# A change to a kernel

A Trainium2 kernel in raw Bass. Each change is traced through the code before it is run; then its result is given, and at the end why.

## The inputs

From the reference program:

~~~python
kernel_name = 'mk_recurrent_d2_jaxref_r8_dc5f8d'
~~~

The reference program's inputs, by name, type and shape:

~~~text
L0_attn_x: float32 [2, 1024, 128]
L0_attn_WQ: float32 [128, 128]
L0_attn_WK: float32 [128, 128]
L0_attn_WV: float32 [128, 128]
L0_attn_WO: float32 [128, 128]
L0_ffn_gate: float32 [128, 8]
L0_ffn_experts_w1: float32 [8, 128, 512]
L0_ffn_experts_w2: float32 [8, 512, 128]
L0_ffn_experts_w3: float32 [8, 128, 512]
L1_attn_W_omega: float32 [128, 128]
L1_attn_b_omega: float32 [128]
L1_attn_log_scale: float32 [128]
L1_attn_ln_gamma: float32 [512]
L1_attn_ln_beta: float32 [512]
L1_attn_W1: float32 [256, 512]
L1_attn_b1: float32 [256]
L1_attn_W2: float32 [128, 256]
L1_attn_b2: float32 [128]
L1_ffn_router_w: float32 [128, 8]
L1_ffn_w0_kernel: float32 [8, 128, 688]
L1_ffn_w1_kernel: float32 [8, 128, 688]
L1_ffn_wo_kernel: float32 [8, 688, 128]
~~~

## The kernel

This version passes the check below. Parts that the changes do not touch are left out, as marked.

~~~python
from contextlib import ExitStack
import numpy as np
import concourse.bass as bass
from concourse import mybir
ALU = mybir.AluOpType
ACT = mybir.ActivationFunctionType
F32 = mybir.dt.float32
BF16 = mybir.dt.bfloat16
I32 = mybir.dt.int32
I16 = mybir.dt.int16
AX_X = mybir.AxisListType.X
P = 128
B, S, D = 2, 1024, 128
T = B * S
NT = T // P
H, DK = 16, 8
HG = 4
NG = B * (H // HG)
QT = S // P
E = 8
I0 = 512
NB0 = 2 * T // P + E - 1
XB0, YB0 = 8, 4
# ... lines 24 to 29 left out
HT = 6
# ... lines 31 to 34 left out
ROW = D + 2
BIG = 3.0e38
# ... lines 37 to 57 left out
def exp_steps(stage):
    half, kt = STAGES[stage]
    heads = [heads_of(j, 512 - max(0, P * kt - 512 * half)) for j in range(HG)]
    return [("exp", stage, h) for h in heads if h]
def max_steps(g, i):
    steps = []
    for j in range(HG):
        for half in range(2 if i >= QT // 2 else 1):
            heads = heads_of(j, min(512, (i + 1) * P - 512 * half))
# ... lines 67 to 69 left out
def exp_units(stages):
    return sum(len(exp_steps(r)) for r in range(stages))
EXP_UNITS = exp_units(NS)
TALL = 96
# ... lines 74 to 76 left out
SCATTER_AT, SCATTER_EVERY = 3 * EXP_UNITS + 20, 3
EXPERTS_AT = (6, 3)
MIDDLE = {2: [("attn_turn", 0)], 4: [("attn_turn", 1)], 7: [("attn_out", 0)], 9: [("attn_out", 1)],
# ... lines 80 to 86 stand in the diff
    def count(step):
        steps.append(step)
        for d in due:
            d[0] -= 1
        while due and due[0][0] <= 0:
            steps.append(due.pop(0)[1])
    for g in range(NG):
        for half in range(2):
            for i in MAX_TILES[half]:
# ... lines 96 to 102 stand in the diff
def routing_step(k, pair):
    turn, rest = divmod(EXP_UNITS * (k - 1) + pair, 2)
    if k < 1 or not rest:
        return []
    if turn < CHOICE_STEPS:
        return [("choice",)]
    if turn == CHOICE_STEPS + 1:
        return [("counts",)]
    return [("position",)] if CHOICE_STEPS + 2 <= turn < CHOICE_STEPS + 2 + POSITION_STEPS else []
def all_plans():
    stream = maxima_stream()
    place = [0, 0]
    def maxima(upto):
        part = []
# ... lines 117 to 129 left out
    for k in range(NG + 1):
        plan = []
        pair = 0
        for r in range(NS):
# ... lines 134 to 153 left out
            if (k, r) == EXPERTS_AT:
                plan.append(("experts0",))
# ... lines 156 to 158 left out
def value_steps(k, r):
# ... lines 160 to 162 left out
        return [("pv", k - 1, NS - 2), ("pv", k - 1, NS - 1), ("evac", k - 1, 1)] if k > 0 else []
    if k == NG:
# ... lines 165 to 170 stand in the diff
    out_t = out.rearrange("b (n p) d -> p (b n) d", p=P)
    qscr = nc.dram_tensor("q_parts", (P, 3, T), BF16, kind="Internal").ap()
    kscr = nc.dram_tensor("k_parts", (P, 3, 3, T), BF16, kind="Internal").ap()
    xs0 = nc.dram_tensor("slots0", (NB0 * P, ROW), F32, kind="Internal").ap()
    dest1 = nc.dram_tensor("dest1", (SLOTS1 + 2 * T, 1), I32, kind="Internal").ap()
    ys = [nc.dram_tensor("results0", (2 * T + NB0 * P, D), F32, kind="Internal").ap(),
          nc.dram_tensor("results1", (2 * T + SLOTS1, D), F32, kind="Internal").ap()]
    with ExitStack() as ctx:
# ... lines 179 to 185 left out
        ident_b, upper_b, before_b, ones_b = (bc[:, i, :] for i in range(4))
# ... lines 187 to 189 left out
        rows = [sb("rows_a", [P, NT, ROW]), sb("rows_b", [P, NT, ROW])]
# ... lines 191 to 201 left out
        posn = sb("posn", [P, 2, NT], I32)
# ... lines 203 to 207 left out
        def region(at, words, dt=F32):
            a = arena[:, at:at + words]
            return a if dt is F32 else a.bitcast(dt)
        QK = region(0, 12288, BF16).rearrange("p (s j o t) -> p s j o t", s=3, j=HG, o=2)
# ... lines 212 to 217 left out
        stacked = region(22784, 1024, BF16).rearrange("p (w t) -> p w t", w=2)
        spread_w = region(23808, HG * KR, BF16).rearrange("p (w j r) -> p w j r", w=2, j=HG)
# ... lines 220 to 226 stand in the diff
        mpart = sb("mpart", [P, 32, 2])
        msm = sb("msm", [P, 4, 32])
# ... lines 229 to 236 left out
        yb0 = region(o, YB0 * ROW).rearrange("p (s c) -> p s c", s=YB0); o += YB0 * ROW
# ... lines 238 to 274 left out
        banks = ctx.enter_context(nc.psum_tensor("banks", [P, 8, 512], F32))
# ... lines 276 to 279 left out
        ring_m = [banks[:, 3 + i, :] for i in range(4)]
        O = banks[:, 7, :]
# ... lines 282 to 288 stand in the diff
            rb_sb h1_ps h1_pre h1_act h2_ps s1_done out_done dve_chain route_op gates_exp gates_d v_ones
            r_done p2_done mem_set zero_o x2_done wg_ps wg_done el_done sqrt_in sqrt_out
            y1_done disp_ps disp_sb oh_ready dest_in sin_done u1_ps g1_ps hid1_done act1_done gate_zero tail_zero xn1_ready refined full_sb r1_done rem1_done sum_in aT0_sb xT0_sb ld_vecs ld_iota"""
        Z = {n: sem(n) for n in names.split()}
        mrow_in = [sem(f"mrow_in{i}") for i in range(2)]
# ... lines 294 to 297 left out
        yb_out = [sem(f"yb_out{i}") for i in range(YB0)]
# ... lines 299 to 316 left out
        def _(sp):
            for b in range(B):
                sp.dma_start(x_in[:, QT * b:QT * b + QT, :], x_t[:, QT * b:QT * b + QT, :]).then_inc(ld_x[b], 16)
# ... lines 320 to 342 left out
            def load_group(g):
                b, hq = divmod(g, H // HG)
                slot = g % 3
                if g < 3 or g == H // HG:
                    sp.wait_ge(qk_store[b], 64)
                if g >= 3:
                    sp.wait_ge(Z["e_ready"], EXP_UNITS * (g - 2))
                sp.dma_start(QK[0:KR, slot, :, 1, :],
                             bass.AP(kscr.tensor, HG * hq * KR * T + b * S,
                                     [[T, KR], [KR * T, HG], [1, S]])).then_inc(slot_in[slot], 16)
                for j in range(HG):
                    sp.dma_start(QK[0:KR, slot, j, 0, :],
                                 bass.AP(qscr.tensor, (HG * hq + j) * DK * 3 * T + b * S,
                                         [[T, 3 * DK], [0, 3], [1, S]])).then_inc(slot_in[slot], 16)
            def load_block(c, j):
                sp.dma_start(xb0[:, c, :], xs0[bass.ds(j * P, P), :]).then_inc(xb_in[c], 16)
            store_parts(0)
            load_group(1)
            def first_blocks():
                sp.wait_ge(Z["scattered"], 16 * 2 * NT)
# ... lines 363 to 372 left out
            def load_results():
                sp.wait_ge(Z["y_done"], NB0)
                for c in range(YB0):
                    sp.wait_ge(yb_out[c], 16 * ((NB0 - c + YB0 - 1) // YB0))
# ... lines 377 to 381 left out
            for g in range(NG):
                if g == EXPERTS_AT[0] + 1:
# ... lines 384 to 389 left out
                    sp.dma_start(iota, bass.AP(pos_rows.tensor, 2 * S, [[0, P], [1, C1]])).then_inc(Z["ld_iota"], 16)
                    first_blocks()
                    later_blocks()
                if g == 0:
# ... lines 394 to 402 stand in the diff
                        store_parts(1)
                if 2 <= g + 2 < NG:
                    load_group(g + 2)
                if g == 0:
                    sp.dma_start(xs0, pad_rows).then_inc(Z["pads_in"], 16)
                    sp.wait_ge(Z["half_ready"], 1)
                    sp.wait_ge(Z["xn_ready"], 1)
                    sp.dma_start(rows[1][:, :, 0:D], xn).then_inc(Z["rows_ready"], 16)
# ... lines 411 to 424 left out
            sp.dma_start(pscale, bass.AP(pos_rows.tensor, 0, [[0, P], [1, S]])).then_inc(Z["ld_L1"], 16)
            sp.dma_start(rpos, bass.AP(pos_rows.tensor, S, [[0, P], [1, S]])).then_inc(Z["ld_L1"], 16)
            sp.wait_ge(Z["pv_done"], NG * NS)
# ... lines 428 to 430 left out
            sp.dma_start(b2_sb, bass.AP(b2.tensor, 0, [[0, P], [1, D]])).then_inc(Z["ld_L1"], 16)
# ... lines 432 to 444 left out
            for e in range(E):
                load_expert(e)
                if e == 5:
                    sp.wait_ge(Z["scattered"], 16 * 4 * NT)
# ... lines 449 to 451 left out
            for c in range(2):
                tiles = slice(8 * c, 8 * c + 8)
# ... lines 454 to 459 left out
        @block.gpsimd
# ... lines 461 to 473 stand in the diff
                    for n in range(NT):
                        pool.wait_ge(Z["hid1_done"], 6 + 3 * (NT * a + n) // 4)
                        pool.indirect_dma_start(dest1, bass.IndirectOffsetOnAxis(ap=posn[:, a, n:n + 1], axis=0),
                                                idt[:, NT * a + n:NT * a + n + 1], None).then_inc(Z["scattered"], 16)
            pool.wait_ge(ld_x[1], 16)
            pool.wait_ge(Z["refined"], 1)
            for n in range(QT, NT):
                ins = pool.tensor_scalar(xn[:, n, :], x_in[:, n, :], mv[:, n, 0:1], rstd[:, 2, n:n + 1], ALU.subtract, ALU.mult)
            ins.then_inc(Z["xn_ready"], 1)
            def second_part(s):
# ... lines 484 to 486 left out
                pool.tensor_tensor(rem1[:, s, :], rem1[:, s, :], first, ALU.subtract).then_inc(Z["r1_done"], 1)
            def third_part(s):
                pool.wait_ge(Z["r1_done"], s + 1)
                pool.wait_ge(Z["p2_done"], s + 5)
# ... lines 491 to 514 stand in the diff
                pool.memset(ew[s][2][0:P - TW, 5, :], 0.0)
            pool.wait_ge(Z["disp_ps"], G1)
# ... lines 517 to 521 left out
            for e in range(E):
                pool.wait_ge(Z["y1_done"], e + 1)
                for m in range(4):
                    pool.indirect_dma_start(
# ... lines 526 to 528 left out
        def _(act):
# ... lines 530 to 533 left out
            def sqrt0_of(b):
                act.wait_ge(Z["sqrt0_in"], b + 1)
                act.activation(rstd[:, 1, QT * b:QT * b + QT], rstd[:, 0, QT * b:QT * b + QT], ACT.Sqrt).then_inc(Z["sqrt0_out"], 1)
# ... lines 537 to 542 left out
            def across_copy(c, ps):
                act.wait_ge(Z["xT_ps"], c + 1)
                act.copy(xnT[:, 512 * c:512 * c + 512], ps).then_inc(Z["xT_sb"], 1)
            def values_copy(c, ps):
                act.wait_ge(Z["v_ps"], c + 1)
                act.copy(V[:, 4 * c:4 * c + 4, :, 0:DK], ps.rearrange("p (n h d) -> p n h d", n=4, h=H)).then_inc(Z["v_sb"], 1)
# ... lines 549 to 552 left out
            for c in range(2):
                cols = slice(512 * c, 512 * c + 512)
                for v in (2 * c, 2 * c + 1):
                    part = (parts_q, parts_k)[v % 2]
                    act.wait_ge(Z["proj_ps"], v + 1)
                    act.copy(part[:, 0, cols], psE[:, v % 2, 0:512]).then_inc(Z["p1_done"], 1)
                if c == 0:
                    across_copy(1, psM[:, 0, :])
                for v in (2 * c, 2 * c + 1):
                    part = (parts_q, parts_k)[v % 2]
                    act.wait_ge(Z["r_done"], v + 1)
                    act.copy(part[:, 1, cols], rem[:, v % 2, :]).then_inc(Z["p2_done"], 1)
# ... lines 565 to 570 left out
            for u in range(0, 4 * HG, 2):
                spread_out(act.copy, u).then_inc(Z["sel_a"], 1)
            for c in range(2, 4):
                across_copy(c, banks[:, 2 * c, :])
            for c in range(2, 4):
                for v in (2 * c, 2 * c + 1):
                    act.wait_ge(Z["proj_ps"], v + 1)
                    act.copy(rem1[:, v - 4, :], banks[:, 1 + v % 2, :]).then_inc(Z["full_sb"], 1)
                    act.copy(parts1[v % 2][:, 0, 512 * (c - 2):512 * (c - 2) + 512], banks[:, 1 + v % 2, :]).then_inc(Z["p1_done"], 1)
                values_copy(c, banks[:, 0, :])
                for v in (2 * c, 2 * c + 1):
                    act.wait_ge(Z["r1_done"], v - 3)
                    act.copy(parts1[v % 2][:, 1, 512 * (c - 2):512 * (c - 2) + 512], rem1[:, v - 4, :]).then_inc(Z["p2_done"], 1)
            def x_copy(c, j):
# ... lines 585 to 587 left out
                act.copy(xT0[:, c % 2, :], turned_in).then_inc(Z["a_sb"], 1)
# ... lines 589 to 594 left out
            def gather_w3(c, j):
# ... lines 596 to 599 left out
                act.copy(w_now[:, c % 2, 1, :], w3_sb[:, bass.ds(e * 512, 512)]).then_inc(Z["w3_now"], 1)
            def experts0():
                act.wait_ge(Z["ld_moe0"], 48)
                act.wait_ge(Z["blkpos_ready"], 1)
                gather_w3(0, 0)
                x_copy(0, 0)
                for j in range(2):
                    gather_w3(j + 1, j + 1)
                    silu(j, j)
                    x_copy(j + 1, j + 1)
                with act.Fori(0, (NB0 - 3) // 2) as i:
                    for c in range(2):
                        gather_w3(c + 1, 2 * i + c + 3)
                        silu(c, 2 * i + c + 2)
                        x_copy(c + 1, 2 * i + c + 3)
                silu(0, NB0 - 1)
            def route_exp(b):
                half = rt[:, 1, QT * b:QT * b + QT, :]
                act.wait_ge(Z["gates_d"], 2 + b)
                act.activation(half, half, ACT.Exp).then_inc(Z["gates_exp"], 1)
            def dispatched(g):
                act.wait_ge(Z["disp_ps"], g + 1)
                ps = banks[:, g, :] if g < G1 // 2 else psM[:, g % 2, :]
                act.copy(XT1[:, :, g, :], ps.rearrange("p (e c) -> p e c", e=E)).then_inc(Z["disp_sb"], 1)
            def gate_half(times, c):
                act.wait_ge(Z["f_done"], 2 * times + c + 1)
# ... lines 626 to 634 stand in the diff
                        act.wait_ge(Z["e_ready"], e + 1)
                        if r >= 4:
                            act.wait_ge(Z["pv_done"], r - 3)
                        act.activation(Pr[:, r % 4, heads[0]:heads[-1] + 1, 0:n],
                                       ring_e[e % 3][:, 0:len(heads) * n].rearrange("p (j c) -> p j c", j=len(heads)), ACT.Exp,
                                       scale=SCALE).then_inc(Z["e_free"], 1)
                        e += 1
                    elif step[0] == "counts":
                        act.wait_ge(Z["gates_d"], 1)
                        act.activation(rs[:, 3, :], rs[:, 2, :], ACT.Exp).then_inc(Z["gates_exp"], 1)
                    elif step[0] == "evac":
# ... lines 646 to 652 stand in the diff
                    elif step[0] == "gate":
                        gate_half(0, step[1])
# ... lines 655 to 659 left out
            for c in range(2, 4):
                act.wait_ge(Z["aT_ps"], c - 1)
                act.copy(attnT[:, 512 * c:512 * c + 512], psM[:, c % 2, :]).then_inc(Z["aT_sb"], 1)
# ... lines 663 to 665 left out
            for c in range(2, 4):
                act.wait_ge(Z["xT_ps"], 3 + c)
                act.copy(xnT[:, 512 * c:512 * c + 512], psM[:, c % 2, :]).then_inc(Z["xT_sb"], 1)
# ... lines 669 to 678 left out
            for e in range(E):
                for k in range(HT):
# ... lines 681 to 697 left out
                    elif (e, k) == (7, 1):
                        act.wait_ge(Z["sum_ps"], 1)
                        act.copy(sums[:, 0, :], psO[:, 0:512]).then_inc(Z["sum_sb"], 1)
            act.wait_ge(Z["sum_ps"], 2)
            act.copy(sums[:, 1, :], psO[:, 512:1024]).then_inc(Z["sum_sb"], 1)
            sqrt_of(2)
            for c in range(4):
                act.wait_ge(Z["rb_ps"], c + 1)
                act.copy(cosT[:, 512 * c:512 * c + 512], psO[:, 512 * (c % 2):512 * (c % 2) + 512]).then_inc(Z["rb_sb"], 1)
# ... lines 707 to 715 left out
        def _(dve):
# ... lines 717 to 769 left out
            R = [rt[:, i, :, :] for i in range(11)]
# ... lines 771 to 805 left out
            for c in range(2):
                cols = slice(512 * c, 512 * c + 512)
                for v in (2 * c, 2 * c + 1):
                    part = (parts_q, parts_k)[v % 2]
# ... lines 810 to 815 left out
                for v in (2 * c, 2 * c + 1):
                    part = (parts_q, parts_k)[v % 2]
# ... lines 818 to 898 left out
                yield dve.tensor_copy(posn[:, 1, :], r_[7]).then_inc(Z["routed"], 1)
# ... lines 900 to 927 left out
            def experts0():
                dve.wait_ge(Z["ld_moe0"], 48)
                dve.wait_ge(Z["e_ready"], EXP_UNITS * EXPERTS_AT[0])
                dve.wait_ge(Z["blkpos_ready"], 1)
                gather_w1(0, 0)
                gather_w1(1, 1)
                hidden(0, 0)
                for j in range(YB0):
                    gather_w1(j + 2, j + 2)
                    hidden(j + 1, j + 1)
                    result(j, j, 0)
                with dve.Fori(0, XLOOPS) as i:
                    for c in range(YB0, YB0 + XB0):
                        gather_w1(c + 2, XB0 * i + c + 2)
                        hidden(c + 1, XB0 * i + c + 1)
                        result(c, XB0 * i + c, XB0 // YB0 * i + c // YB0)
                for j in range(XB0 * XLOOPS + YB0, NB0):
                    if j + 2 < NB0:
                        gather_w1(j + 2, j + 2)
                    if j + 1 < NB0:
                        hidden(j + 1, j + 1)
                    result(j, j, j // YB0)
# ... lines 950 to 962 left out
            def route_max(b):
                R, r_, _ = halves(b)
                link(dve.tensor_reduce(r_[0], R[0], AX_X, ALU.max))
                dve.tensor_tensor(R[1], R[0], over_experts(r_[0]), ALU.subtract).then_inc(Z["gates_d"], 1)
            def route_choice(b):
# ... lines 968 to 975 left out
                dve.sem_inc(Z["selb_ready"], 1)
                link(dve.scalar_tensor_tensor(R[3], chosen[0], 0.0, chosen[1], ALU.is_equal, ALU.mult))
            def route_places(b, ps, read):
                R, _, chosen = halves(b)
# ... lines 980 to 985 left out
                dve.sem_inc(read, 1)
                link(dve.scalar_tensor_tensor(R[10], R[6], 1.0, R[3], ALU.add, ALU.mult))
                link(dve.tensor_tensor(R[4], R[4], R[10], ALU.add))
            def one_hot(g, dst):
                dve.tensor_tensor(dst.rearrange("p i (e c) -> p i e c", e=E),
                                  iota.unsqueeze(1).unsqueeze(1).to_broadcast([P, 2, E, C1]),
# ... lines 992 to 998 stand in the diff
            for k in range(-1, NG + 1):
                for step in PLANS[k]:
                    if step[0] == "p1":
                        _, g, heads, i, half = step
# ... lines 1003 to 1013 stand in the diff
                        unit += 1
                    elif step[0] == "logits":
                        c = step[1]
                        ps = unit_ready()
                        dve.tensor_copy(rt[:, 0, 4 * c:4 * c + 4, :], ps[:, 0:4 * E].rearrange("p (n e) -> p n e", e=E)).then_inc(Z["lg_sb"], 1)
                        dve.wait_ge(Z["lg_sb"], c + 1)
                        dve.sem_inc(Z["m_free"], 1)
                        unit += 1
# ... lines 1022 to 1025 left out
                    elif step[0] == "counts":
                        ps = unit_ready()
# ... lines 1028 to 1030 left out
                        dve.sem_inc(Z["m_free"], 1)
                        unit += 1
# ... lines 1033 to 1060 stand in the diff
                                          ps[:, :, :, 0:DK], rc[:, :, :].unsqueeze(3).to_broadcast([P, 4, HG, DK]),
                                          ALU.mult).then_inc(Z["m_free"], 1)
                        unit += 1
                    elif step[0] == "experts0":
                        experts0()
                    elif step[0] == "combine":
                        combine(ld_y[step[1]], 32, step[1])
                    elif step[0] == "attn_turn":
                        c = step[1]
                        dve.tensor_copy(attnT0[:, 512 * c:512 * c + 512], unit_ready()).then_inc(Z["aT0_sb"], 1)
                        dve.wait_ge(Z["aT0_sb"], c + 1)
                        dve.sem_inc(Z["m_free"], 1)
                        unit += 1
                    elif step[0] == "attn_out":
                        c = step[1]
                        dve.tensor_copy(s_sb[:, 4 * c:4 * c + 4, :], unit_ready().rearrange("p (n d) -> p n d", d=D)).then_inc(Z["m_free"], 1)
# ... lines 1077 to 1083 stand in the diff
                        (norm_moments, norm_rows)[step[1]](0)
                    elif step[0] == "x_turn":
                        c = step[1]
                        dve.tensor_copy(xnT[:, 512 * c:512 * c + 512], unit_ready()).then_inc(Z["xT0_sb"], 1)
                        dve.wait_ge(Z["xT0_sb"], c + 1)
                        dve.sem_inc(Z["m_free"], 1)
                        unit += 1
                    elif step[0] == "logits1":
# ... lines 1092 to 1098 stand in the diff
                    elif step[0] == "route_places":
                        route_places(0, unit_ready(), Z["m_free"])
                        unit += 1
# ... lines 1102 to 1105 left out
            for c in range(2, 4):
                tiles = slice(4 * c, 4 * c + 4)
# ... lines 1108 to 1114 left out
            dve.tensor_copy(R[0][:, QT:NT, :], psE[:, 0, 0:QT * E].rearrange("p (n e) -> p n e", e=E)).then_inc(Z["lg_sb"], 1)
# ... lines 1116 to 1151 left out
                dve.tensor_copy(posn[:, a, :], r_[2 + a]).then_inc(Z["routed"], 1)
# ... lines 1153 to 1249 left out
            def hidden1(s, e, k):
# ... lines 1251 to 1255 left out
                at = 0 if k == HT - 1 else 512
# ... lines 1257 to 1313 left out
        def _(pe):
# ... lines 1315 to 1347 left out
            def counts(l, n, ps):
# ... lines 1349 to 1352 left out
            def places1(b, ps):
# ... lines 1354 to 1357 left out
                part = tiles.rearrange("p a (g i) e -> p a i g e", i=2)
# ... lines 1359 to 1374 left out
            for u in range(4 * HG):
# ... lines 1376 to 1379 left out
                    pe.wait_ge(Z["sel_d" if u % 2 else "sel_a"], u // 2 - 1)
                pe.matmul(banks[0:KR, SPREAD_BANK[u % 4], :], spread_w[0:3 * HG * DK, w, j, :],
# ... lines 1382 to 1388 stand in the diff
                if not isinstance(j, int) or j >= 1:
                    pe.wait_ge(Z["a_sb"], j)
                pe.transpose(turned_in, xb0[:, c % XB0, 0:D], ident).then_inc(Z["a_ps"], 1)
            expert = [pe.alloc_register(f"expert{c}") for c in range(4)]
            def read_expert(c, j):
                pe.reg_load(expert[c % 4], blk_e[0:1, bass.ds(j, 1)])
# ... lines 1395 to 1415 left out
            def experts0():
                pe.wait_ge(Z["ld_moe0"], 48)
                pe.wait_ge(Z["blkpos_ready"], 1)
                read_expert(0, 0)
                turn_in(0, 0, 1)
                for j in range(3):
                    up(j, j)
                    turn_in(j + 1, j + 1, 1)
                    if j >= 1:
                        down(j - 1, j - 1)
                with pe.Fori(0, XLOOPS) as i:
                    for c in range(3, 3 + XB0):
                        up(c, XB0 * i + c)
                        turn_in(c + 1, XB0 * i + c + 1, i + (c + 1) // XB0 + 1)
                        down(c - 1, XB0 * i + c - 1)
                for j in range(XB0 * XLOOPS + 3, NB0):
                    up(j, j, last=j == NB0 - 1)
                    if j + 1 < NB0:
                        turn_in(j + 1, j + 1, (j + 1) // XB0 + 1)
                    down(j - 1, j - 1)
                down(NB0 - 1, NB0 - 1)
            unit = 0
            e = 0
# ... lines 1439 to 1445 stand in the diff
                for step in PLANS[k]:
                    if step[0] == "exp":
                        _, stage, heads = step
                        half, kt = STAGES[stage]
                        q, slot = max(P * kt, 512 * half), k % 3
                        n = 512 * half + 512 - q
                        if e == 0:
                            pe.wait_ge(Z["v_sb"], 4)
# ... lines 1454 to 1460 stand in the diff
                            ins = pe.matmul(ring_e[e % 3][:, at * n:at * n + n], QK[:, slot, j, 1, P * kt:P * kt + P],
                                            QK[:, slot, j, 0, q:q + n], start=True, stop=kt // 4 != half)
                            if kt // 4 == half:
                                ins = pe.matmul(ring_e[e % 3][:, at * n:at * n + P], upper_b, ident_b, start=False, stop=True)
                        ins.then_inc(Z["e_ready"], 1)
                        e += 1
                    elif step[0] == "p1":
                        _, g, heads, i, half = step
                        slot = g % 3
                        if g > loaded:
                            if g > 0:
                                pe.wait_ge(slot_in[slot], 16 * (HG + 1) * (g // 3 + (slot > 0)))
                            loaded = g
                        if g == 0 and half == 0:
                            pe.wait_ge(Z["sel_a"], 2 * (heads[-1] + 1))
                            pe.wait_ge(Z["sel_d"], 2 * (heads[-1] + 1))
                            if unit in (1, 3):
                                pe.wait_ge(Z["xT_sb"], 3 + unit // 2)
                        n = min(512, (i + 1) * P - 512 * half)
# ... lines 1480 to 1488 stand in the diff
                        v = step[1]
                        pe.wait_ge(Z["xT_sb"], v // 2 + 1)
# ... lines 1491 to 1502 left out
                    elif step[0] == "logits":
# ... lines 1504 to 1508 left out
                        ins.then_inc(Z["m_ready"], 1)
                        unit += 1
                    elif step[0] == "counts":
                        ps = unit_free()
                        counts(0, 128, ps)
                        pe.wait_ge(Z["pre_ps"], 1)
                        pe.sem_inc(Z["m_ready"], 1)
                        unit += 1
                    elif step[0] == "maxrow":
                        _, g, half = step
# ... lines 1519 to 1527 stand in the diff
                        _, g, stage = step
                        half, kt = STAGES[stage]
                        b, hq = divmod(g, H // HG)
                        q, r = max(P * kt - 512 * half, 0), NS * g + stage
                        pe.wait_ge(Z["e_free"], EXP_UNITS * g + exp_units(stage + 1))
                        if kt == 0 and r > 0:
                            pe.wait_ge(Z["o_evac"], 2 * g + half)
                        elif kt == 0:
                            pe.wait_ge(Z["zero_o"], 1)
                        for j in range(HG):
                            ins = pe.matmul(O[32 * j:32 * j + DK + 1, q:512], V[:, QT * b + kt, HG * hq + j, :],
                                            Pr[:, r % 4, j, 0:512 - q], start=(kt == 0), stop=(kt == 4 * half + 3))
                        ins.then_inc(Z["pv_done"], 1)
                    elif step[0] == "turn":
                        _, g, half = step
                        pe.wait_ge(Z["o_evac"], 2 * g + half + 1)
                        ps = unit_free()
# ... lines 1545 to 1557 stand in the diff
                        ps = unit_free()
                        for n in range(4):
                            ins = pe.transpose(ps[:, P * n:P * n + P], attn[:, 4 * step[1] + n, :], ident)
                        ins.then_inc(Z["m_ready"], 1)
                        unit += 1
                    elif step[0] == "attn_out":
# ... lines 1564 to 1569 left out
                        ins.then_inc(Z["m_ready"], 1)
                        unit += 1
                    elif step[0] == "x_turn":
# ... lines 1573 to 1576 left out
                        ins.then_inc(Z["m_ready"], 1)
                        unit += 1
                    elif step[0] == "places1":
                        ps = unit_free()
                        places1(0, ps)
                        pe.wait_ge(Z["pre_ps"], 2)
                        pe.sem_inc(Z["m_ready"], 1)
                        unit += 1
                    elif step[0] == "logits1":
                        ps = unit_free()
                        pe.wait_ge(Z["xT0_sb"], 2)
                        for n in range(QT):
# ... lines 1589 to 1595 stand in the diff
                ins.then_inc(Z["aT_ps"], 1)
            for c in range(2, 4):
# ... lines 1598 to 1734 left out
def shape_constants():
# ... lines 1736 to 1744 left out
    slot = np.arange(E)[None, :] * C1 + 1 + 0 * n[:, None]
# ... lines 1746 to 1787 left out
~~~

## The check

Each version is built for the chip and then run in the instruction-level simulator with its race detector on. The run must end, and the outputs must be finite and agree with the reference within bounds. A version can fail by a data race, a semaphore race, a deadlock, NaN or inf, wrong values, a read of memory that it has not written, or a refusal by the build. The simulator fills memory that was never written with NaN and refuses most reads of bytes that still belong to an earlier tile.

## Change 1, to the kernel above

~~~diff
--- before.py
+++ after.py
@@ -80,7 +80,7 @@
           16: [("combine", 0)], 19: [("combine", 1)], 21: [("gate", 0), ("gate", 1)], 25: [("finish", 0)], 26: [("finish", 1)],
           28: [("norm", 0)], 30: [("norm", 1)], 39: [("x_turn", 0)], 41: [("x_turn", 1)], 45: [("logits1",)], 46: [("route_max",)], 49: [("route_exp",), ("scale",)], 50: [("route_choice",)], 56: [("places1",)], 57: [("route_places",)]}
 MAX_TILES = ((3, 0, 2, 1), (7, 4, 6, 5))
-OPENING, LEAD, ROW_DELAY = 22, 40, 3
+OPENING, LEAD, ROW_DELAY, POOL_DELAY = 22, 40, 3, 6
 SECOND = {2: [("project", 4)], 3: [("project", 5)], 4: [("values", 2)], 7: [("project", 6)], 8: [("project", 7)], 10: [("values", 3)]}
 def maxima_stream():
     steps, due = [], []
@@ -96,7 +96,7 @@
                 for step in max_steps(g, i):
                     count(step)
             steps.append(("negmax", g, half))
-            due.append([ROW_DELAY, ("maxrow", g, half)])
+            due.append([ROW_DELAY if g + half == 0 else POOL_DELAY, ("maxrow", g, half)])
     for d in due:
         steps += [("pad",)] * d[0] + [d[1]]
     return steps
@@ -165,6 +165,22 @@
         return []
     return [("pv", k, r - 3), ("pv", k, r - 2)] + ([("evac", k, 0)] if r - 2 == QT // 2 - 1 else [])
 PLANS = all_plans()
+RING_STEPS = ("p1", "logits", "counts", "maxrow", "turn", "attn_turn", "attn_out", "x_turn", "places1", "logits1")
+def ring_tables():
+    frees, unit_of, reads_before, reads = [], {}, {}, 0
+    for k in range(-1, NG + 1):
+        for step in PLANS[k]:
+            if step[0] in RING_STEPS:
+                unit_of[step] = len(frees)
+            if step[0] == "maxrow":
+                frees.append(("mrow_ready", 2 * step[1] + step[2] + 1))
+            elif step[0] in RING_STEPS:
+                reads += 1
+                frees.append(("m_free", reads))
+            elif step[0] in ("negmax", "experts0"):
+                reads_before[step] = reads
+    return frees, unit_of, reads_before, reads
+FREES, UNIT_OF, READS_BEFORE, READS = ring_tables()
 def build(nc, x, WQ, WK, WV, WO, gate, w1, w2, w3, WomT, b_om, log_scale, gamma, beta, W1T, b1, W2T, b2,
           router, w0k, w1k, wok, consts, pos_rows, ids, pad_rows, spread_rows, out):
     x_t = x.rearrange("b (n p) d -> p (b n) d", p=P)
@@ -220,7 +236,7 @@
         V = region(20480, NT * H * 9).rearrange("p (n h d) -> p n h d", n=NT, h=H)
         OT = region(22784, 1024)
         mrow = region(23808, 1024, BF16).rearrange("p (s t) -> p s t", s=2)
-        MP = region(24832, 1024, BF16).rearrange("p (s m c) -> p s m c", s=2, m=32)
+        MP = region(24832, 2 * QT * 3 * HG // 2, BF16).rearrange("p (s i c) -> p s i c", s=2, i=QT)
         x_in = region(AW + 12288, 2048).rearrange("p (n d) -> p n d", d=D)
         wqkv = region(AW + 14336, 512).rearrange("p (w d) -> p w d", w=4)
         tail_mask = region(AW + 16512, 256, BF16)
@@ -282,7 +298,7 @@
         turned_in, mixed = banks[:, 4, 0:P], banks[:, 5, 0:D]
         names = """sum_ps sum_sb ld_const bc_done rows_in half_ready sqrt0_in sqrt0_out ld_spread stacked_done sel_ps sel_a sel_d ld_proj ld_moe0 ld_posr ld_L1 pads_in pads1_in xn_ready xT_ps xT_sb proj_ps
             p1_done rem_done v_ps v_sb ld_gate lg_ps lg_sb selb_ready pre_ps pre_sb routed
-            m_ready m_free e_ready e_free pv_done o_evac turned mp_ready mrow_ready
+            m_ready top_done mp_op m_free e_ready e_free pv_done o_evac mp_ready mrow_ready
             aT_ps aT_sb s_ps rows_ready scattered blkpos_ready a_ps a_sb g_ps u_ps
             sg_done hid_done w1_now w3_now y_ps y_done f_done gated ew_free om_ps om_done
             phi_ready abs_ready trig_done ctx_ready sq_done st_ps wprep cb_ps rb_diag rb_ps
@@ -394,9 +410,8 @@
                     sp.wait_ge(Z["rows_in"], 16 * 9)
                 for half in range(2):
                     sp.wait_ge(Z["mrow_ready"], 2 * g + half + 1)
-                    for j in range(HG):
-                        sp.dma_start(QK[TALL:TALL + 3, g % 3, j, 0, 512 * half:512 * half + 512],
-                                     mrow[32 * j:32 * j + 3, g % 2, 512 * half:512 * half + 512]).then_inc(mrow_in[half], 16)
+                    sp.dma_start(QK[TALL:TALL + 3, g % 3, :, 0, 512 * half:512 * half + 512],
+                                 mrow[0:3 * HG, g % 2, 512 * half:512 * half + 512]).then_inc(mrow_in[half], 16)
                     if (g, half) == (EXPERTS_AT[0] + 1, 0):
                         load_results()
                     elif (g, half) == (0, 0):
@@ -461,13 +476,15 @@
         def _(pool):
             pool.memset(V, 1.0).then_inc(Z["v_ones"], 1)
             pool.memset(mpart[:, :, :], -BIG).then_inc(Z["mem_set"], 1)
-            pool.memset(MP, 0.0).then_inc(Z["mem_set"], 1)
-            def scatter_rows():
-                for a in range(2):
-                    for n in range(NT):
-                        pool.wait_ge(Z["e_ready"], SCATTER_AT + SCATTER_EVERY * (NT * a + n))
-                        pool.indirect_dma_start(xs0, bass.IndirectOffsetOnAxis(ap=posn[:, a, n:n + 1], axis=0),
-                                                rows[a][:, n, :], None).then_inc(Z["scattered"], 16)
+            def scatter_row(i):
+                a, n = divmod(i, NT)
+                if i == 0:
+                    pool.wait_ge(Z["pads_in"], 16)
+                    pool.wait_ge(Z["routed"], 1)
+                    pool.wait_ge(Z["rows_ready"], 16)
+                pool.wait_ge(Z["e_ready"], SCATTER_AT + SCATTER_EVERY * i)
+                pool.indirect_dma_start(xs0, bass.IndirectOffsetOnAxis(ap=posn[:, a, n:n + 1], axis=0),
+                                        rows[a][:, n, :], None).then_inc(Z["scattered"], 16)
             def scatter_destinations():
                 for a in range(2):
                     pool.wait_ge(Z["routed"], 2 + a)
@@ -491,24 +508,48 @@
                 part = parts1[s % 2][:, :, 512 * (s // 2):512 * (s // 2) + 512]
                 pool.tensor_tensor(part[:, 2, :], rem1[:, s, :], part[:, 1, :], ALU.subtract).then_inc(Z["rem1_done"], 1)
             for s in (0, 2):
+                if s == 2:
+                    pool.wait_ge(Z["mp_ready"], 1)
                 second_part(s)
                 second_part(s + 1)
                 third_part(s)
                 third_part(s + 1)
-            pool.wait_ge(Z["pads_in"], 16)
-            pool.wait_ge(Z["routed"], 1)
-            pool.wait_ge(Z["rows_ready"], 16)
-            scatter_rows()
             def scatter_results(c, j):
                 pool.wait_ge(Z["y_done"], j + 1)
                 pool.nop(nofuse=True)
                 pool.indirect_dma_start(ys[0], bass.IndirectOffsetOnAxis(ap=yb0[:, c, ID_META:ROW].bitcast(I32), axis=0),
                                         yb0[:, c, 0:D], None).then_inc(yb_out[c], 16)
-            with pool.Fori(0, NB0 // YB0) as i:
-                for c in range(YB0):
-                    scatter_results(c, YB0 * i + c)
-            for j in range(NB0 // YB0 * YB0, NB0):
-                scatter_results(j % YB0, j)
+            def experts0():
+                with pool.Fori(0, NB0 // YB0) as i:
+                    for c in range(YB0):
+                        scatter_results(c, YB0 * i + c)
+                for j in range(NB0 // YB0 * YB0, NB0):
+                    scatter_results(j % YB0, j)
+            def negated(g, half):
+                tiles, at = slice(4 * half, 4 * half + 4), 2 * g + half
+                mp = MP[:, g % 2, tiles, :].rearrange("p i (a j) -> p j i a", j=HG)
+                top, low = (msm[:, i, :].rearrange("p (j i) -> p j i", j=HG)[:, :, tiles] for i in range(2))
+                pool.wait_ge(Z["top_done"], at)
+                pool.tensor_copy(mp[:, :, :, 0], top).then_inc(Z["mp_op"], 1)
+                pool.wait_ge(Z["mp_op"], 3 * at - 2)
+                pool.tensor_tensor(low, top, mp[:, :, :, 0], ALU.subtract).then_inc(Z["mp_op"], 1)
+                pool.wait_ge(Z["mp_op"], 3 * at - 1)
+                pool.tensor_copy(mp[:, :, :, 1], low).then_inc(Z["mp_op"], 1)
+                pool.wait_ge(Z["mp_op"], 3 * at)
+                pool.tensor_tensor(mp[:, :, :, 2], low, mp[:, :, :, 1], ALU.subtract).then_inc(Z["mp_ready"], 1)
+            e = 0
+            moved = 0
+            for k in range(-1, NG + 1):
+                for step in PLANS[k]:
+                    if step[0] == "exp":
+                        e += 1
+                        while moved < 2 * NT and SCATTER_AT + SCATTER_EVERY * moved <= e:
+                            scatter_row(moved)
+                            moved += 1
+                    elif step[0] == "negmax" and step[1:] != (0, 0):
+                        negated(*step[1:])
+                    elif step[0] == "experts0":
+                        experts0()
             pool.wait_ge(Z["pads1_in"], 32)
             pool.wait_ge(Z["pv_done"], NG * NS)
             for s in range(2):
@@ -626,9 +667,16 @@
                 act.activation(ya[:, 8 * c:8 * c + 8, :], ya[:, 8 * c:8 * c + 8, :], ACT.Silu).then_inc(Z["gated"], 1)
             act.wait_ge(qk_store[0], 64)
             e = 0
-            for k in range(NG + 1):
+            for k in range(-1, NG + 1):
                 for step in PLANS[k]:
-                    if step[0] == "exp":
+                    if step[0] == "maxrow" and step[1:] != (0, 0):
+                        _, g, half = step
+                        unit = UNIT_OF[step]
+                        act.wait_ge(Z["m_ready"], unit + 1)
+                        if g >= 2:
+                            act.wait_ge(mrow_in[half], 16 * (g - 1))
+                        act.copy(mrow[0:3 * HG, g % 2, 512 * half:512 * half + 512], ring_m[unit % 4][0:3 * HG, :]).then_inc(Z["mrow_ready"], 1)
+                    elif step[0] == "exp":
                         _, stage, heads = step
                         half, kt = STAGES[stage]
                         r, n = NS * k + stage, 512 - max(0, P * kt - 512 * half)
@@ -646,7 +694,7 @@
                         _, g, half = step
                         act.wait_ge(Z["pv_done"], NS * g + (NS if half else QT // 2))
                         if g >= 1:
-                            act.wait_ge(Z["turned"], 2 * (g - 1) + half + 1)
+                            act.wait_ge(Z["m_ready"], UNIT_OF[("turn", g - 1, half)] + 1)
                         act.copy(OT[:, 512 * half:512 * half + 512], O).then_inc(Z["o_evac"], 1)
                     elif step[0] == "experts0":
                         experts0()
@@ -992,7 +1040,7 @@
                                   R[4][:, 2 * g:2 * g + 2, :].unsqueeze(3).to_broadcast([P, 2, E, C1]), ALU.is_equal).then_inc(Z["oh_ready"], 1)
             choice, positions = choice0(), positions0()
             unit = 0
-            dve.wait_ge(Z["mem_set"], 2)
+            dve.wait_ge(Z["mem_set"], 1)
             def unit_ready():
                 dve.wait_ge(Z["m_ready"], unit + 1)
                 return ring_m[unit % 4]
@@ -1003,11 +1051,11 @@
                         n = min(512, (i + 1) * P - 512 * half)
                         ps = unit_ready()
                         part = mpart[:, :, :].rearrange("p (j i) h -> p j i h", j=HG)[:, heads[0]:heads[-1] + 1, i, half]
-                        if len(heads) > 1:
-                            ins = dve.tensor_reduce(part, ps[:, 0:len(heads) * n].rearrange("p (j c) -> p j c", j=len(heads)), AX_X, ALU.max)
-                        elif i // 4 == half:
-                            ins = dve.tensor_tensor_reduce(ps[:, 0:n], ps[:, 0:n], tail_mask[:, 512 - n:512], 1.0, -BIG,
-                                                           ALU.add, ALU.max, part)
+                        if i // 4 == half:
+                            for at in range(len(heads)):
+                                unmasked = ps[:, at * n:at * n + n]
+                                ins = dve.tensor_tensor_reduce(unmasked, unmasked, tail_mask[:, 512 - n:512], 1.0, -BIG,
+                                                               ALU.add, ALU.max, part[:, at:at + 1])
                         else:
                             ins = dve.tensor_reduce(part, ps[:, 0:n], AX_X, ALU.max)
                         ins.then_inc(Z["m_free"], 1)
@@ -1033,28 +1081,29 @@
                     elif step[0] == "negmax":
                         _, g, half = step
                         tiles = slice(4 * half, 4 * half + 4)
-                        mp = MP[:, g % 2, :, :].rearrange("p (j i) c -> p j i c", j=HG)[:, :, tiles, :]
+                        mp = MP[:, g % 2, tiles, :].rearrange("p i (a j) -> p j i a", j=HG)
                         top, low = (msm[:, i, :].rearrange("p (j i) -> p j i", j=HG)[:, :, tiles] for i in range(2))
-                        dve.wait_ge(Z["m_free"], unit)
+                        dve.wait_ge(Z["m_free"], READS_BEFORE[step])
+                        if (g, half) != (0, 0):
+                            if g > 0:
+                                dve.wait_ge(Z["mp_ready"], 2 * g + half - 1)
+                            dve.tensor_reduce(top, mpart[:, :, :].rearrange("p (j i) h -> p j i h", j=HG)[:, :, tiles, :], AX_X, ALU.max,
+                                              negate=True).then_inc(Z["top_done"], 1)
+                            continue
                         link(dve.tensor_reduce(top, mpart[:, :, :].rearrange("p (j i) h -> p j i h", j=HG)[:, :, tiles, :], AX_X, ALU.max))
                         link(dve.tensor_scalar(mp[:, :, :, 0], top, -1.0, None, ALU.mult))
                         link(dve.scalar_tensor_tensor(low, top, -1.0, mp[:, :, :, 0], ALU.mult, ALU.subtract))
                         link(dve.tensor_copy(mp[:, :, :, 1], low))
                         dve.tensor_tensor(mp[:, :, :, 2], low, mp[:, :, :, 1], ALU.subtract).then_inc(Z["mp_ready"], 1)
                     elif step[0] == "maxrow":
-                        _, g, half = step
-                        ps = unit_ready()
-                        if g >= 2:
-                            dve.wait_ge(mrow_in[half], 64 * (g - 1))
-                        dve.tensor_copy(mrow[:, g % 2, 512 * half:512 * half + 512], ps).then_inc(Z["mrow_ready"], 1)
-                        dve.wait_ge(Z["mrow_ready"], 2 * g + half + 1)
-                        dve.sem_inc(Z["m_free"], 1)
+                        if step[1:] == (0, 0):
+                            dve.tensor_copy(mrow[0:3 * HG, 0, 0:512], unit_ready()[0:3 * HG, :]).then_inc(Z["mrow_ready"], 1)
                         unit += 1
                     elif step[0] == "turn":
                         _, g, half = step
                         b, hq = divmod(g, H // HG)
                         ps = unit_ready().rearrange("p (n j c) -> p n j c", n=4, j=HG)
-                        dve.wait_ge(Z["m_free"], unit)
+                        dve.wait_ge(Z["m_free"], FREES[unit][1] - 1)
                         link(dve.reciprocal(rc[:, :, :], ps[:, :, :, DK]))
                         n0 = QT * b + 4 * half
                         dve.tensor_tensor(attn[:, n0:n0 + 4, 32 * hq:32 * hq + 32].rearrange("p n (j d) -> p n j d", j=HG),
@@ -1077,7 +1126,7 @@
                         unit += 1
                     elif step[0] == "finish":
                         if step[1] == 0:
-                            dve.wait_ge(Z["m_free"], unit)
+                            dve.wait_ge(Z["m_free"], FREES[unit - 1][1])
                             dve.wait_ge(Z["ld_posr"], 16)
                         link(finish(0, step[1]))
                     elif step[0] == "norm":
@@ -1092,7 +1141,7 @@
                         dve.tensor_copy(R[0][:, 0:QT, :], unit_ready()[:, 0:QT * E].rearrange("p (n e) -> p n e", e=E)).then_inc(Z["m_free"], 1)
                         unit += 1
                     elif step[0] == "route_max":
-                        dve.wait_ge(Z["m_free"], unit)
+                        dve.wait_ge(Z["m_free"], FREES[unit - 1][1])
                         route_max(0)
                     elif step[0] == "route_choice":
                         route_choice(0)
@@ -1382,7 +1431,6 @@
                           stacked[0:3 * HG * DK, w, 512 * half:512 * half + 512], start=True, stop=True).then_inc(Z["sel_ps"], 1)
             pe.wait_ge(Z["v_sb"], 2)
             pe.wait_ge(Z["bc_done"], 1)
-            pe.wait_ge(Z["mem_set"], 2)
             pe.wait_ge(Z["sel_d"], 2 * HG - 1)
             def turn_in(c, j, uses):
                 pe.wait_ge(xb_in[c % XB0], 16 * uses)
@@ -1439,7 +1487,8 @@
             loaded = -1
             def unit_free():
                 if unit >= 4:
-                    pe.wait_ge(Z["m_free"], unit - 3)
+                    name, n = FREES[unit - 4]
+                    pe.wait_ge(Z[name], n)
                 return ring_m[unit % 4]
             pe.wait_ge(Z["rows_in"], 16 * 9)
             for k in range(-1, NG + 1):
@@ -1454,7 +1503,7 @@
                             pe.wait_ge(Z["full_sb"], 4)
                             pe.wait_ge(Z["p1_done"], 8)
                         if kt == 0 and heads[0] == 0:
-                            pe.wait_ge(mrow_in[half], 64 * (k + 1))
+                            pe.wait_ge(mrow_in[half], 16 * (k + 1))
                         if e >= 3:
                             pe.wait_ge(Z["e_free"], e - 2)
                         for at, j in enumerate(heads):
@@ -1480,9 +1529,7 @@
                         ps = unit_free()
                         for at, j in enumerate(heads):
                             ins = pe.matmul(ps[:, at * n:at * n + n], QK[0:TALL, slot, j, 0, P * i:P * i + P],
-                                            QK[0:TALL, slot, j, 1, 512 * half:512 * half + n], start=True, stop=len(heads) == 1)
-                            if len(heads) > 1:
-                                ins = pe.matmul(ps[:, at * n + n - P:at * n + n], ident_b, upper_b, start=False, stop=True)
+                                            QK[0:TALL, slot, j, 1, 512 * half:512 * half + n], start=True, stop=True)
                         ins.then_inc(Z["m_ready"], 1)
                         unit += 1
                     elif step[0] == "project":
@@ -1519,9 +1566,7 @@
                         pe.wait_ge(Z["mp_ready"], 2 * g + half + 1)
                         ps = unit_free()
                         for i in range(4):
-                            for j in range(HG):
-                                ins = pe.matmul(ps[32 * j:32 * j + 32, P * i:P * i + P],
-                                                MP[:, g % 2, j * QT + 4 * half + i, :], ident_b, start=True, stop=True)
+                            ins = pe.matmul(ps[0:3 * HG, P * i:P * i + P], MP[:, g % 2, 4 * half + i, :], ident_b, start=True, stop=True)
                         ins.then_inc(Z["m_ready"], 1)
                         unit += 1
                     elif step[0] == "pv":
@@ -1545,13 +1590,12 @@
                         for n in range(4):
                             q = P * (4 * half + n)
                             ins = pe.transpose(ps[:, P * n:P * n + P], OT[:, q:q + P], ident)
-                        ins.then_inc(Z["turned"], 1)
-                        pe.wait_ge(Z["turned"], 2 * g + half + 1)
-                        pe.sem_inc(Z["m_ready"], 1)
+                        ins.then_inc(Z["m_ready"], 1)
                         unit += 1
                     elif step[0] == "experts0":
                         pe.wait_ge(Z["e_free"], e)
-                        pe.wait_ge(Z["m_free"], unit)
+                        pe.wait_ge(Z["m_free"], READS_BEFORE[step])
+                        pe.wait_ge(Z["mrow_ready"], sum(name == "mrow_ready" for name, _ in FREES[:unit]))
                         experts0()
                         pe.wait_ge(Z["y_done"], NB0)
                     elif step[0] == "attn_turn":
@@ -1589,7 +1633,7 @@
                             ins = pe.matmul(ps[:, E * n:E * n + E], xnT[:, P * n:P * n + P], gate_sb[:, 1, 0:E], start=True, stop=True)
                         ins.then_inc(Z["m_ready"], 1)
                         unit += 1
-            pe.wait_ge(Z["m_free"], unit)
+            pe.wait_ge(Z["m_free"], READS)
             for c in range(2, 4):
                 for n in range(4):
                     ins = pe.transpose(psM[:, c % 2, P * n:P * n + P], attn[:, 4 * c + n, :], ident)
~~~

### Trace

1. The diff, hunk by hunk.
   - The delay before most `maxrow` steps becomes 6 (`POOL_DELAY`). For (0,0) it stays 3.
   - `ring_tables()` gives per-unit release semaphores (`FREES`, `UNIT_OF`, `READS_BEFORE`, `READS`).
   - `MP` becomes [P, 2, 8, 12] bf16, 96 words instead of 1024.
   - `turned` goes; `top_done` and `mp_op` arrive.
   - SP moves one DMA per (g, half) in place of four, so `mrow_in` counts 16.
   - Pool loses the `MP` memset and walks the plans: scatters, `negated`, `experts0`.
   - ACT walks plans from k=-1 and copies every `maxrow` except (0,0).
   - DVE masks every diagonal tile itself, and `negmax` shrinks to one reduce, except for (0,0).
   - PE drops the mask matmuls in `p1`, writes 12 rows per `maxrow`, and drops one `mem_set` wait.

2. `MP` layout. Column c splits as `(a j)`, so `mp` is [p, j, i, a] and row 4a+j of the product is part a of head j. The four instructions of `negated` write a=0, 1 and 2 for four heads and four tiles, which is all 12 columns that PE reads from `MP[:, g % 2, 4 * half + i, :]`. The memset is therefore not needed. `lhsT` is [128,12], giving `ps[0:12, 128 columns]`. ACT and DVE read only `[0:3 * HG]`, so no unwritten PSUM row is touched.

3. The DMA. The source is 12 partitions × 512 and the destination is 3 partitions × 4 × 512. Element order is a, then j, then column on both sides, so row 4a+j lands in partition 96+a, head j. Is a shape mismatch refused? `load_group` already pairs a two-dimensional `QK[0:KR, slot, j, 0, :]` with a three-dimensional `[[T, 3 * DK], [0, 3], [1, S]]`. Neither SBUF side steps partitions outside dim 0, which the Trainium skill's DMA page forbids. Three engines share the work and the semaphore still gains 16.

4. `mrow_in` counts. PE waits `16 * (k + 1)` and ACT waits `16 * (g - 1)` for the DMA of g-2; both match. Could DMA (g+1, half) be in flight together with (g, half)? For g+1 up to 5, `load_group` waits for all exps of group g, and those follow PE's own `mrow_in` wait. For groups 6 and 7, PE must issue `maxrow` (6,0) and (7,0) first. With 38 p1 units per group and a lead of about 40, (6,0) falls inside k=5, after PE's wait for group 5, and (7,0) inside k=6, after its wait for group 6. The lines placing it are left out, but the old code had the same order with a shorter delay.

5. Masking. n=128 packs four heads and n=256 two; these occur only for i=0, 1 in half 0 and i=4, 5 in half 1, where `i // 4 == half`. The `else` branch therefore always has one head and n=512. `tail_mask[:, 512 - n:512]` puts the causal block on the last 128 columns of each head's slice. The first p1 tile is i=3, a masked single head even before, so the mask's load is already needed at that time. The last reduce carries `m_free`. VectorE is strict FIFO, so the earlier slices are covered.

6. `top_done` and `mp_op`. (0,1) gives `at`=1: Pool waits `top_done` 1, then `mp_op` 1, 2, 3. (1,0) gives `at`=2: 4, 5, 6. Last, (7,1) gives 15: 43, 44, 45, against three increments per call. DVE rewrites `top` after `mp_ready` ≥ 2g+half-1, the value reached by (g-1, half), so Pool has finished reading. That wait also covers `low`. Arithmetic: `negate=True` makes `top` = -max, then the bf16 part and two remainders, equal to the old values.

7. Does two-engine `mp_ready` race? DVE raises it to 1 for (0,0), then Pool alone. Pool waits `mp_ready` 1 at `s == 2`, before any `negated`. Does that wait deadlock? DVE needs 4+1+4+2=11 p1 units. ACT's first-round copies (v=4, 5) need `r1_done` 1 and 2, which Pool posts at s=0. The copies of v=6, 7 and `values_copy(3)` come before ACT's wait for `r1_done` 3. So PE's printed work up to unit 11 does not need Pool's second round. DVE itself copies `maxrow` (0,0), so ACT may stay behind.

8. `mrow_ready` likewise: DVE posts 1, ACT the rest. The (0,1) row is 30 p1 units later, and PE waited `mrow_ready` 1 four units after (0,0), so ACT's increment is ordered after DVE's.

9. MP slot reuse. Pool writes slot g%2 while PE may still read `maxrow` (g-2, half)? DVE has waited `m_ready` for p1 units after that `maxrow`; then comes `top_done`; then Pool. Ordered.

10. Ring release. A bank of unit u is rewritten at u+4 after `FREES[u]`: either the ACT/DVE row copy or a DVE read count. Every non-`maxrow` ring step adds one to `m_free` on DVE (`places1` through `route_places`). `turn` waits `FREES[unit][1] - 1`, the reads before it. `finish` and `route_max` use `FREES[unit - 1][1]`, wrong only if that unit were a `maxrow`. The `logits1` unit at 45 precedes `route_max` at 46. By the lead count the unit before `finish` at 25 is group 7's last p1; the row (7,1) comes later in the plan.

11. The removed `turned` wait. The last transpose now increments `m_ready` directly, and `evac` waits `UNIT_OF[turn] + 1`; the increment is on the producing instruction.

12. Cycles. ACT, Pool, PE and DVE walk the same plan order, so a row waits only on earlier steps. Does the later `maxrow` still precede its exp? For (k,1) it is near counted step 38k+44, while half 1 starts at pair 11, which with lead 40 reaches 38k+51; the generator is unprinted. Scatters: 134+93=227 is at most 228, so all 32 are issued before `experts0` in k=6. `scatter_row(0)` now makes Pool wait `routed` in line; the routing turns start at k=1 and the first scatter is in k=3.

13. `experts0` reuses the ring's banks 3, 4 and 5. PE waits `READS_BEFORE` plus the `mrow_ready` count so far, and ACT posts those before its own `experts0`.

14. `unit_of[step]` needs hashable `heads`; `heads_of` is left out, so no verdict rests on it.

15. Weighing. No certain fault was found. The riskiest new access is Pool's write of `MP` and read of `msm`, closed by `pool.wait_ge(Z["top_done"], at)` and DVE's `mp_ready` wait. The residual risk is a deadlock from the longer delay in unprinted plan code. The forecast is a pass.

Verdict before the run: it passes the check (chance of passing: 77 in 100).

### Result

The version passed the check. It also gave the right result on a Trainium2 chip.

## Why change 1 passed

A near version deadlocked:

~~~text
DeadlockException: Deadlock detected!
simulate(): machine quiescent with 6 timeline(s) still parked — deadlock:
  Core 0: ACT waits for PE, PE waits for ACT.
  The program has branches, so an instruction said to be still to come may never run.
  Core 0: ACT is stuck at I-1860 (TensorCopy, kernel.py:629): a_ps (Sem150) is 0 and must be >= 1. PE I-6651 (Matmult, kernel.py:1439) would add 1, but comes 2 instructions after I-6648, where PE is stuck; 14 more instructions would add to it.
[cut]
~~~

From that version to this one:

~~~diff
--- before.py
+++ after.py
@@ -1596,5 +1596,5 @@
                         pe.wait_ge(Z["e_free"], e)
                         pe.wait_ge(Z["m_free"], READS_BEFORE[step])
-                        pe.wait_ge(Z["mrow_ready"], 2 * NG)
+                        pe.wait_ge(Z["mrow_ready"], sum(name == "mrow_ready" for name, _ in FREES[:unit]))
                         experts0()
                         pe.wait_ge(Z["y_done"], NB0)
~~~

The place that could most easily break is PE's entry to `experts0`. The experts reuse `ring_m` banks 3, 4 and 5, so PE must know that the rows in those banks have been read. This change splits those reads between two engines: `m_free` no longer counts the row copies, which ACT posts on `mrow_ready` after the first.

The line that asks for the row copies is `pe.wait_ge(Z["mrow_ready"], sum(name == "mrow_ready" for name, _ in FREES[:unit]))`. It asks only for rows whose `maxrow` step PE has already issued. ACT walks the same `PLANS`, so it posts them before its own `experts0()`.

The near version waited for `2 * NG`, which is 16: all rows of all eight groups. ACT copies rows that come later in the plan only after `experts0()` returns. Its message has ACT stuck with `a_ps` at 0, the wait for PE's first `turn_in` transpose, and PE stuck at I-6648, two instructions before the matmult that would add 1. The message does not name I-6648's semaphore; the one differing line makes it likely the `mrow_ready` wait. PE also issues the remaining `maxrow` matmuls only after that point, so 16 could not arrive.

The rule comes from the code: a wait at a plan step must not demand what comes only in a later step that cannot be reached while it waits.

The trace in hindsight. Step 13 decided it: it names the bank reuse, both counts and that ACT posts those rows before its own `experts0`. It did not work out that a count of all 16 would close a cycle, which the near run shows. One sentence of step 4 is false: SP sends the row DMAs of group g+1 after `load_group(g + 2)`, whose wait on `e_ready` covers exps at most through group g-1, not group g. The order there rests on the plan position of `maxrow`, the argument that the step gives only for groups 6 and 7. Recounted: 38 p1 and 38 exp units per group, 134 + 93 = 227 against 228, `mp_op` 43 to 45 at `at` = 15, 96 words for `MP`. Steps 4, 10, 12 and 14 leaned on left-out plan lines: the lead, the position of rows against exps, and whether `heads` can be a key. The pass settles the build and the feared deadlock.

To carry over. When part of a shared ring's reads moves to another engine's semaphore, check that each full-drain wait counts only the reads placed before it in the common plan, not the total for the whole run.
